# Spreading router work in the layer kernel: logits copy to the Scalar engine, bf16 mask and combine-weight parts to GpSimd, no forced flush of routing steps

A Trainium2 kernel in raw Bass, reviewed for correctness before it was run.

## The reference

~~~python
import numpy as np
import jax
import jax.numpy as jnp
def _softmax(x, axis=-1):
    return jax.nn.softmax(x, axis=axis)
def _gelu(x):
    return jax.nn.gelu(x, approximate=True)
def _silu(x):
    return jax.nn.silu(x)
def _sigmoid(x):
    return jax.nn.sigmoid(x)
def _layernorm(x, axis=-1, eps=1e-05):
    m = jnp.mean(x, axis=axis, keepdims=True)
    v = jnp.var(x, axis=axis, keepdims=True)
    return (x - m) / jnp.sqrt(v + eps)
def _scatter_add(tgt, idx, src, axis=0):
    return tgt.at[idx].add(src)
def _segment_sum(src, seg, n):
    return jax.ops.segment_sum(src, seg, n)
kernel_name = 'mk_prb_d1_jaxref_r4_4b33e9'
def setup_inputs(seed: int=0):
    np.random.seed(seed)
    _w = jnp.asarray
    def _L0_attn_setup():
        import jax, jax.numpy as jnp
        import numpy as np
        GAMMA = 0.96875
        key = jax.random.key(seed)
        kx, kq, kk, kv = jax.random.split(key, 4)
        B, T, D = (4, 512, 256)
        x = jax.random.normal(kx, (B, T, D), dtype=jnp.float32)
        Wq = jax.random.normal(kq, (D, D), dtype=jnp.float32) * (1.0 / np.sqrt(D))
        Wk = jax.random.normal(kk, (D, D), dtype=jnp.float32) * (1.0 / np.sqrt(D))
        Wv = jax.random.normal(kv, (D, D), dtype=jnp.float32) * (1.0 / np.sqrt(D))
        return {'x': x, 'Wq': Wq, 'Wk': Wk, 'Wv': Wv}
    _L0_attn_in = _L0_attn_setup()
    def _L0_ffn_setup():
        import jax, jax.numpy as jnp
        import numpy as np
        B, S, H = (1, 512, 256)
        E, K = (16, 4)
        G, TG = (4, 2)
        I_MOE = 128
        N_SH = 2
        SCALE = 2.5
        def _mlp(x, gw, uw, dw):
            return jax.nn.silu(x @ gw.T) * (x @ uw.T) @ dw.T
        def _route(x2d, router_weight, e_bias):
            T = x2d.shape[0]
            scores = jax.nn.sigmoid(x2d @ router_weight.T)
            sc = scores + e_bias[None, :]
            group_scores = jnp.sum(jax.lax.top_k(sc.reshape(T, G, E // G), 2)[0], axis=-1)
            _, gidx = jax.lax.top_k(group_scores, TG)
            gmask = jnp.zeros((T, G), sc.dtype).at[jnp.arange(T)[:, None], gidx].set(1.0)
            smask = jnp.repeat(gmask, E // G, axis=1)
            masked = jnp.where(smask > 0, sc, 0.0)
            _, tidx = jax.lax.top_k(masked, K)
            tw = jnp.take_along_axis(scores, tidx, axis=1)
            tw = tw / (jnp.sum(tw, axis=-1, keepdims=True) + 1e-20)
            tw = tw * SCALE
            return (tidx, tw)
        def _moe_forward(hidden_states, router_weight, e_bias, gate_w, up_w, down_w, sh_gate_w, sh_up_w, sh_down_w):
            orig_shape = hidden_states.shape
            x = hidden_states.reshape(-1, H)
            T = x.shape[0]
            tidx, tw = _route(x, router_weight, e_bias)
            g = jnp.einsum('th,eih->tei', x, gate_w)
            u = jnp.einsum('th,eih->tei', x, up_w)
            h = jax.nn.silu(g) * u
            yo = jnp.einsum('tei,ehi->teh', h, down_w)
            combine = jnp.zeros((T, E), tw.dtype).at[jnp.arange(T)[:, None], tidx].add(tw)
            routed = jnp.einsum('te,teh->th', combine, yo)
            shared = _mlp(hidden_states.reshape(-1, H), sh_gate_w, sh_up_w, sh_down_w)
            return (routed + shared).reshape(orig_shape)
        key = jax.random.key(seed)
        ks = jax.random.split(key, 9)
        s = 0.02
        return {'hidden_states': jax.random.normal(ks[0], (B, S, H), jnp.float32), 'router_weight': jax.random.normal(ks[1], (E, H), jnp.float32) * s, 'e_bias': jnp.zeros((E,), jnp.float32), 'gate_w': jax.random.normal(ks[2], (E, I_MOE, H), jnp.float32) * s, 'up_w': jax.random.normal(ks[3], (E, I_MOE, H), jnp.float32) * s, 'down_w': jax.random.normal(ks[4], (E, H, I_MOE), jnp.float32) * s, 'sh_gate_w': jax.random.normal(ks[5], (N_SH * I_MOE, H), jnp.float32) * s, 'sh_up_w': jax.random.normal(ks[6], (N_SH * I_MOE, H), jnp.float32) * s, 'sh_down_w': jax.random.normal(ks[7], (H, N_SH * I_MOE), jnp.float32) * s}
    _L0_ffn_in = _L0_ffn_setup()
    _d = {'L0_attn_x': _L0_attn_in['x'], 'L0_attn_Wq': _L0_attn_in['Wq'], 'L0_attn_Wk': _L0_attn_in['Wk'], 'L0_attn_Wv': _L0_attn_in['Wv'], 'L0_ffn_router_weight': _L0_ffn_in['router_weight'], 'L0_ffn_e_bias': _L0_ffn_in['e_bias'], 'L0_ffn_gate_w': _L0_ffn_in['gate_w'], 'L0_ffn_up_w': _L0_ffn_in['up_w'], 'L0_ffn_down_w': _L0_ffn_in['down_w'], 'L0_ffn_sh_gate_w': _L0_ffn_in['sh_gate_w'], 'L0_ffn_sh_up_w': _L0_ffn_in['sh_up_w'], 'L0_ffn_sh_down_w': _L0_ffn_in['sh_down_w']}
    _x0 = _d['L0_attn_x']
    _d['L0_attn_x'] = jax.random.normal(jax.random.fold_in(jax.random.key(seed), 1), (4, 2048, 256), dtype=_x0.dtype)
    del _x0
    return _d
def reference(L0_attn_x, L0_attn_Wq, L0_attn_Wk, L0_attn_Wv, L0_ffn_router_weight, L0_ffn_e_bias, L0_ffn_gate_w, L0_ffn_up_w, L0_ffn_down_w, L0_ffn_sh_gate_w, L0_ffn_sh_up_w, L0_ffn_sh_down_w):
    def _L0_attn_ref(x, Wq, Wk, Wv):
        import jax, jax.numpy as jnp
        import numpy as np
        GAMMA = 0.96875
        B, T, _ = x.shape
        D = Wq.shape[1]
        Q = jnp.einsum('bti,id->btd', x, Wq)
        K = jnp.einsum('bti,id->btd', x, Wk)
        V = jnp.einsum('bti,id->btd', x, Wv)
        gamma = jnp.asarray(GAMMA, x.dtype)
        m = jnp.einsum('btd,bt->td', K, V.sum(axis=-1))
        def step(s, mt):
            s_new = gamma * s + mt
            return (s_new, s_new)
        _, states = jax.lax.scan(step, jnp.zeros((D,), x.dtype), m[1:])
        S = jnp.concatenate([states[:1], states], axis=0)
        S = S.reshape(-1, T).T
        return S[None, :, :] * Q
    def _L0_ffn_ref(hidden_states, router_weight, e_bias, gate_w, up_w, down_w, sh_gate_w, sh_up_w, sh_down_w):
        import jax, jax.numpy as jnp
        import numpy as np
        B, S, H = (1, 512, 256)
        E, K = (16, 4)
        G, TG = (4, 2)
        I_MOE = 128
        N_SH = 2
        SCALE = 2.5
        def _mlp(x, gw, uw, dw):
            return jax.nn.silu(x @ gw.T) * (x @ uw.T) @ dw.T
        def _route(x2d, router_weight, e_bias):
            T = x2d.shape[0]
            scores = jax.nn.sigmoid(x2d @ router_weight.T)
            sc = scores + e_bias[None, :]
            group_scores = jnp.sum(jax.lax.top_k(sc.reshape(T, G, E // G), 2)[0], axis=-1)
            _, gidx = jax.lax.top_k(group_scores, TG)
            gmask = jnp.zeros((T, G), sc.dtype).at[jnp.arange(T)[:, None], gidx].set(1.0)
            smask = jnp.repeat(gmask, E // G, axis=1)
            masked = jnp.where(smask > 0, sc, 0.0)
            _, tidx = jax.lax.top_k(masked, K)
            tw = jnp.take_along_axis(scores, tidx, axis=1)
            tw = tw / (jnp.sum(tw, axis=-1, keepdims=True) + 1e-20)
            tw = tw * SCALE
            return (tidx, tw)
        def _moe_forward(hidden_states, router_weight, e_bias, gate_w, up_w, down_w, sh_gate_w, sh_up_w, sh_down_w):
            orig_shape = hidden_states.shape
            x = hidden_states.reshape(-1, H)
            T = x.shape[0]
            tidx, tw = _route(x, router_weight, e_bias)
            g = jnp.einsum('th,eih->tei', x, gate_w)
            u = jnp.einsum('th,eih->tei', x, up_w)
            h = jax.nn.silu(g) * u
            yo = jnp.einsum('tei,ehi->teh', h, down_w)
            combine = jnp.zeros((T, E), tw.dtype).at[jnp.arange(T)[:, None], tidx].add(tw)
            routed = jnp.einsum('te,teh->th', combine, yo)
            shared = _mlp(hidden_states.reshape(-1, H), sh_gate_w, sh_up_w, sh_down_w)
            return (routed + shared).reshape(orig_shape)
        return _moe_forward(hidden_states, router_weight, e_bias, gate_w, up_w, down_w, sh_gate_w, sh_up_w, sh_down_w)
    x = L0_attn_x
    xn = _layernorm(x, axis=-1)
    x = x + _L0_attn_ref(xn, L0_attn_Wq, L0_attn_Wk, L0_attn_Wv) + _L0_ffn_ref(xn, L0_ffn_router_weight, L0_ffn_e_bias, L0_ffn_gate_w, L0_ffn_up_w, L0_ffn_down_w, L0_ffn_sh_gate_w, L0_ffn_sh_up_w, L0_ffn_sh_down_w)
    return x
_drawn_inputs = setup_inputs
def setup_inputs(seed=0):
    import zlib
    import numpy as np
    out = dict(_drawn_inputs(seed))
    spreads = {'L0_ffn_e_bias': (0.0, 0.8)}
    factors = {'L0_ffn_router_weight': 8.0,
     'L0_ffn_gate_w': 8.0,
     'L0_ffn_up_w': 8.0,
     'L0_ffn_down_w': 8.0,
     'L0_ffn_sh_gate_w': 8.0,
     'L0_ffn_sh_up_w': 8.0,
     'L0_ffn_sh_down_w': 8.0}
    for name, (base, spread) in spreads.items():
        noise = np.random.default_rng([zlib.crc32(name.encode()), seed]).standard_normal(out[name].shape)
        drawn = base * np.exp(spread * noise) if base else spread * noise
        out[name] = jnp.asarray(drawn.astype(out[name].dtype))
    for name, factor in factors.items():
        out[name] = (out[name] * factor).astype(out[name].dtype)
    return out
~~~

## The kernel before

This version passed the check below.

Parts that the change does not touch are left out, as marked.

~~~python
from contextlib import ExitStack
import concourse.bass as bass
from concourse import mybir
ALU = mybir.AluOpType
ACT = mybir.ActivationFunctionType
AX_X = mybir.AxisListType.X
F32 = mybir.dt.float32
F32R = mybir.dt.float32r
BF16 = mybir.dt.bfloat16
I32 = mybir.dt.int32
P = 128
GAMMA = 0.96875
LN_EPS = 1e-5
TOP_GROUPS = 2
TOP_EXPERTS = 4
ROUTE_SCALE = 2.5
class Program:
    def __init__(self, new_semaphore):
        self.new_semaphore = new_semaphore
        self.sems = {}
        self.steps = {e: [] for e in ("sync", "scalar", "vector", "gpsimd", "tensor")}
        self.waited = {e: {} for e in self.steps}
    def sem(self, name):
        if name not in self.sems:
            self.sems[name] = [self.new_semaphore(name), 0]
        return self.sems[name]
    def wait(self, engine, *tokens):
        for name, value in [t for t in tokens if t is not None]:
            if self.waited[engine].get(name, 0) < value:
                self.waited[engine][name] = value
                handle = self.sem(name)[0]
                self.steps[engine].append(lambda e, handle=handle, value=value: e.wait_ge(handle, value))
    def do(self, engine, name, instruction, *tokens, by=1):
        self.wait(engine, *tokens)
        entry = self.sem(name)
        entry[1] += by
        self.steps[engine].append(lambda e, h=entry[0]: instruction(e).then_inc(h, by))
        return (name, entry[1])
    def more(self, engine, instruction, *tokens):
        self.wait(engine, *tokens)
        self.steps[engine].append(instruction)
    def dma(self, engine, slot, out, in_, *tokens):
# ... lines 43 to 48 left out
def layer_kernel(nc, x, wq, wk, wv, router, bias, experts, out):
    B, T, D = x.shape
    KC = D // P
    NE = router.shape[1]
    F = P
    NU = experts.shape[0]
    NSH = NU - NE
    WN = experts.shape[2]
    GATE, UP, DOWN = 0, KC * F, 2 * KC * F
    NG = T // P
    GT = B * P
    RG = 4
    EG = 4
    EPG = NE // EG
    RT = RG * B
    RC = NE + 2
    SG = 2
    x_tiles = x.rearrange("b (g p) d -> g p b d", p=P)
    out_tiles = out.rearrange("b (g p) d -> g p b d", p=P)
    xt_dram = nc.dram_tensor("xn_transposed", [NG, P, KC * GT], F32, kind="Internal").ap()
    xs_dram = nc.dram_tensor("x_plus_shared", [NG, P, B * D], F32, kind="Internal").ap()
    with ExitStack() as ctx:
        def sb(name, shape, dt=F32):
            return ctx.enter_context(nc.sbuf_tensor(name, shape, dt))
        def bank(name, shape):
            return ctx.enter_context(nc.psum_tensor(name, shape, F32))
# ... lines 75 to 92 left out
        NZ = 32
        zeros16 = sb("zeros16", [1, P], BF16)
        XR = 4
# ... lines 96 to 127 left out
        chosen = sb("chosen", [P, RT, NE])
        chosen16 = sb("chosen16", [P, RT * NE], BF16)
        combine16 = sb("combine16", [P, NG * B, 3 * NE], BF16)
        counts = sb("counts", [1, NG * NE], I32)
# ... lines 132 to 139 left out
        prog = Program(lambda name: ctx.enter_context(nc.semaphore(name)))
        do, more, dma, wait = prog.do, prog.more, prog.dma, prog.wait
        def flat(ap):
            return ap.rearrange("p a b -> p (a b)")
        def past(tokens, g):
            return tokens[g] if g >= 0 else None
        z = do("gpsimd", "c_pool", lambda e: e.memset(ident[:, :], 0.0))
        const = {}
        const["ident"] = do("gpsimd", "c_pool", lambda e: e.affine_select(
            out=ident[:, :], in_=ident[:, :], compare_op=ALU.not_equal, fill=1.0, base=0,
            pattern=[[-1, P]], channel_multiplier=1), z)
        do("gpsimd", "c_pool", lambda e: e.memset(minus_half[:, :], -0.5))
        do("gpsimd", "c_pool", lambda e: e.memset(gamma_col[:, :], GAMMA))
        z = do("gpsimd", "c_pool", lambda e: e.memset(pick[:, :], 0.0))
        for k in range(3):
            z = do("gpsimd", "c_pool", lambda e, k=k: e.affine_select(
                out=pick[:, :], in_=pick[:, :], compare_op=ALU.not_equal, fill=1.0, base=-k * NE,
                pattern=[[-1, NE]], channel_multiplier=1), z)
        z = do("gpsimd", "c_pool", lambda e: e.memset(earlier[:, :, :], 0.0))
        for i in range(1, EG):
            z = do("gpsimd", "c_pool", lambda e, i=i: e.memset(earlier[:, i, 0:i], 1.0), z)
        z = do("gpsimd", "c_pool", lambda e: e.memset(restart[:, :, :], 1.0))
        z = do("gpsimd", "c_pool", lambda e: e.memset(restart[:, :, 0:1], 0.0), z)
        do("gpsimd", "c_pool", lambda e: e.memset(ones16[:, :], 1.0))
        z = do("gpsimd", "c_pool", lambda e: e.memset(zeros16[:, :], 0.0))
        const["all"] = z
        const["ident16"] = do("scalar", "c_act", lambda e: e.copy(ident16[:, :], ident[:, :]), const["ident"])
        def split(landed, raw, hi, lo, free=(), engine="gpsimd"):
            h = do("scalar", "w_hi", lambda e: e.copy(hi, raw), landed, *free)
            l = do(engine, "w_lo_" + engine, lambda e: e.tensor_tensor(lo, raw, hi.bitcast(F32), ALU.subtract),
                   landed, h, *free)
            return [h, l]
        def unit_slot(u):
            return u if u < NE else NE - NSH + (u - NE)
        unit_ready = {}
        staging = flat(state[:, :, :])
        staged = [0]
        def stage(n):
            staged[0] += n
            return staging[:, staged[0] - n:staged[0]]
        def split_unit(u, landed, raw, free=(), engine="gpsimd"):
            s = unit_slot(u) * WN
            unit_ready[u] = split(landed, raw, w_hi[:, s:s + WN], w_lo[:, s:s + WN], free, engine)
        x_loaded, xn_done, t_done, xt_done, xh_done, xl_done, xt_stored = {}, {}, {}, {}, {}, {}, {}
        moments, norm_ready = {}, {}
        xs_added, xs_stored, lg_done, vs_done, y_done, yt_done = {}, {}, {}, {}, {}, {}
        yh_done, yl_done, scanned, routed, score_done = {}, {}, {}, {}, {}
        last = {}
        def A_load(g):
            x_loaded[g] = dma("sync", f"x{g % XR}", xr[:, g % XR, :, :], x_tiles[g], past(xs_stored, g - XR))
        def A_moments(g):
            s, r = g % XR, g % 2
            for b in range(B):
                bn = do("vector", "bn", lambda e, b=b: e.bn_stats(stat[:, b, :], xr[:, s, b, :]),
                        x_loaded[g], last.get("aggr"))
            for b in range(B):
                ag = do("vector", "bn", lambda e, b=b: e.bn_aggr(mean_var[:, r, b, :], stat[:, b, :]), bn,
                        past(norm_ready, g - 2))
            last["aggr"] = ag
            moments[g] = ag
        def A_rstd(g):
            r, ag = g % 2, moments[g]
            ve = do("gpsimd", "rstd", lambda e: e.tensor_scalar(
                var_eps[:, :], mean_var[:, r, :, 1], LN_EPS, None, ALU.add), ag, last.get("rstd"))
            do("gpsimd", "rstd", lambda e: e.tensor_scalar(neg_mean[:, :], mean_var[:, r, :, 0], -1.0, None, ALU.mult))
            rs = do("gpsimd", "rstd", lambda e: e.tensor_tensor(
                rstd[:, r, :], var_eps[:, :], minus_half[:, :], ALU.pow), ve, const["all"],
                past(xn_done, g - 2))
            last["rstd"] = norm_ready[g] = do("gpsimd", "rstd", lambda e: e.tensor_tensor(
                shift[:, r, :], neg_mean[:, :], rstd[:, r, :], ALU.mult), rs)
        def A_xn(g):
            s, r = g % XR, g % 2
            for b in range(B):
                xn_done[g] = do("scalar", "xn", lambda e, b=b: e.activation(
                    xn[:, r, b, :], xr[:, s, b, :], ACT.Identity, bias=shift[:, r, b:b + 1], scale=rstd[:, r, b:b + 1]),
                    norm_ready[g], past(y_done, g - 2), past(t_done, g - 2))
        def A_transpose(g):
            r = g % 2
            wait("tensor", const["ident"], xn_done[g], past(xt_done, g - 1))
            for c in range(KC):
                for b in range(B):
# ... lines 221 to 226 left out
        def A_keep(g):
            r = g % 2
            xt_done[g] = do("scalar", "xt", lambda e: e.copy(xt[:, r, :], flat(tq_ps[:, :, :])),
                            t_done[g], past(xt_stored, g - 2), past(xl_done, g - 2))
            xt_stored[g] = dma("sync", f"xts{r}", xt_dram[g], xt[:, r, :], xt_done[g])
        def A_split(g, free):
            r = g % 2
            xh_done[g] = do("scalar", "xh", lambda e: e.copy(xh[:, r, :], xt[:, r, :]), xt_done[g], *free)
            engine = "vector" if g == 0 else "gpsimd"
            xl_done[g] = do(engine, "xl_" + engine, lambda e: e.tensor_tensor(
                xl[:, r, :], xt[:, r, :], xh[:, r, :].bitcast(F32), ALU.subtract), xh_done[g], *free)
        def parts(hi_l, lo_l, hi_r, lo_r):
            return ((hi_l, hi_r), (hi_l, lo_r), (lo_l, hi_r))
        def A_logits(g):
            r = g % 2
            wait("tensor", xh_done[g], xl_done[g], last.get("rps_read"), *router_ready)
            for b in range(B):
                col = b * 2 * RC
                for c in range(KC):
                    tok = slice(c * GT + b * P, c * GT + (b + 1) * P)
                    more("tensor", lambda e, b=b, c=c, tok=tok, col=col: e.matmul(
                        r_ps[:, col:col + 2 * RC], xh[:, r, tok], rw_parts[:, c, :], start=(c == 0), stop=False,
                        skip_group_check=True))
                    f = lambda e, b=b, c=c, tok=tok, col=col: e.matmul(
                        r_ps[:, col:col + RC], xl[:, r, tok], rw_parts[:, c, 0:RC], start=False,
                        stop=(c == KC - 1), skip_group_check=True)
                    if (b, c) == (B - 1, KC - 1):
                        lg_done[g] = do("tensor", "lg", f)
                    else:
                        more("tensor", f)
        def A_logits_out(g):
            lg = logits[:, g % RG, :].rearrange("p (b r) -> p b r", r=RC)
            ps = r_ps[:, 0:B * 2 * RC].rearrange("p (b k r) -> p k b r", k=2, r=RC)
            hi = do("vector", "lgc", lambda e: e.tensor_copy(lg, ps[:, 0]),
                    lg_done[g], past(score_done, g // RG - 1))
            vs_done[g] = do("vector", "lgc", lambda e: e.tensor_tensor(lg, lg, ps[:, 1], ALU.add), hi)
            last["rps_read"] = vs_done[g]
        def A_values(g):
            r = g % 2
            v = lambda b: logits[:, g % RG, b * RC + NE:b * RC + NE + 1]
            t = do("vector", "y", lambda e: e.tensor_scalar(y[:, :], xn[:, r, 0, :], v(0), None, ALU.mult),
                   vs_done[g], past(yt_done, g - 1))
            for b in range(1, B):
                t = do("vector", "y", lambda e, b=b: e.scalar_tensor_tensor(
                    y[:, :], xn[:, r, b, :], v(b), y[:, :], ALU.mult, ALU.add), t)
            y_done[g] = t
        def A_y_transpose(g):
            wait("tensor", y_done[g], last.get("mps_read"))
            for c in range(KC):
                f = lambda e, c=c: e.transpose(m_ps[:, c * P:(c + 1) * P], y[:, c * P:(c + 1) * P], ident[:, :])
                if c == KC - 1:
                    yt_done[g] = do("tensor", "yt", f)
                else:
                    more("tensor", f)
        def A_y_split(g):
            half = slice((g % SG) * P, (g % SG + 1) * P)
            ps = m_ps[:, 0:D].rearrange("p (c t) -> p c t", c=KC)
            yh_done[g] = do("scalar", "yh", lambda e: e.copy(yh[:, :, half], ps), yt_done[g], last.get("m"))
            yl_done[g] = do("vector", "yl", lambda e: e.tensor_tensor(
                yl[:, :, half], ps, yh[:, :, half].bitcast(F32), ALU.subtract), yh_done[g], last.get("m"))
            last["mps_read"] = yl_done[g]
        def A_scan(g):
            wait("tensor", yh_done[g], yl_done[g], *wk_ready)
            n = SG * P
            for c in range(KC):
# ... lines 292 to 303 left out
            for c in range(KC):
                a = 1 if t0 == 0 else 0
                init = 0.0 if t0 == 0 else state[:, c, t0 - 1:t0]
                s = do("vector", "scan", lambda e, c=c, a=a, init=init: e.tensor_tensor_scan(
                    state[:, c, t0 + a:t0 + n], gamma_col[:, :].broadcast_to([P, n - a]), m_ps[:, c * n + a:(c + 1) * n], init,
                    ALU.mult, ALU.add), last["m"], last.get(f"scan{c}"), const["all"], *staging_free)
                last[f"scan{c}"] = s
            if t0 == 0:
                s = do("vector", "scan", lambda e: e.tensor_copy(state[:, :, 0:1], state[:, :, 1:2]), s)
            last["mps_read"] = last["scan"] = s
        def A_unit(q, s):
            r, w = q % 2, unit_slot(NE + s) * WN
            for name, ps, base, free in (("gate", gate_ps, GATE, last.get("silu")), ("up", up_ps, UP, last.get("hid"))):
                wait("tensor", xh_done[q], xl_done[q], free, *unit_ready[NE + s])
                k = 0
                for c in range(KC):
                    ws = slice(w + base + c * F, w + base + (c + 1) * F)
                    xs = slice(c * GT, (c + 1) * GT)
                    for l, m in parts(w_hi[:, ws], w_lo[:, ws], xh[:, r, xs], xl[:, r, xs]):
                        f = lambda e, l=l, m=m, k=k, ps=ps: e.matmul(ps[:, :], l, m, start=(k == 0), stop=(k == 3 * KC - 1))
                        k += 1
                        if k == 3 * KC:
# ... lines 326 to 329 left out
        def A_hidden():
            prev_hid, prev_down = last.get("hid"), last.get("down")
            last["silu"] = do("scalar", "silu", lambda e: e.activation(gated[:, :], gate_ps[:, :], ACT.Silu),
                              last["gate"], prev_hid)
            last["hid"] = do("vector", "hid", lambda e: e.tensor_tensor(hid[:, :], gated[:, :], up_ps[:, :], ALU.mult),
                             last["silu"], last["up"], last.get("hh"), last.get("hl"))
        def A_hidden_split(prev_down):
            last["hh"] = do("scalar", "hh", lambda e: e.copy(hid_hi[:, :], hid[:, :]), last["hid"], prev_down)
            last["hl"] = do("gpsimd", "hl", lambda e: e.tensor_tensor(
                hid_lo[:, :], hid[:, :], hid_hi[:, :].bitcast(F32), ALU.subtract), last["hh"], prev_down)
        def down_products(e, w, first):
            for b in range(B):
# ... lines 342 to 344 left out
                    ins = e.matmul(y_ps[:, b // 2, col], l, m, start=(first and b % 2 == 0 and k == 0),
                                   stop=(k == 2), skip_group_check=True)
            return ins
        def A_down(q, s):
            w = unit_slot(NE + s) * WN + DOWN
            last["down"] = do("tensor", "down", lambda e: down_products(e, slice(w, w + D), s == 0),
                              last["hh"], last["hl"], last.get("y_read"))
        def A_add_shared(q):
            xs_added[q] = do("vector", "xs", lambda e: e.tensor_tensor(
                xr[:, q % XR, :, :].rearrange("p b d -> p (b d)"),
                xr[:, q % XR, :, :].rearrange("p b d -> p (b d)"), flat(y_ps[:, :, :]), ALU.add),
                last["down"], xn_done[q])
            last["y_read"] = xs_added[q]
            xs_stored[q] = dma("sync", f"xss{q % XR}", xs_dram[q], flat(xr[:, q % XR, :, :]), xs_added[q])
        def A_route(n):
            cols = RT * NE
            lg = logits[:, :, :].rearrange("p g (b r) -> p (g b) r", r=RC)[:, :, 0:NE]
            score_done[n] = do("scalar", "score", lambda e: e.activation(score[:, :, :], lg, ACT.Sigmoid),
                               vs_done[RG * n + RG - 1], last.get("routed"))
            t = score_done[n]
            yield
            def v(f, *tokens):
                return do("vector", "route", f, *tokens)
            sc, sb3 = flat(score[:, :, :]), biased[:, :, :]
            t = v(lambda e: e.tensor_tensor(sb3, score[:, :, :], bias_all[:, :].unsqueeze(1).broadcast_to([P, RT, NE]), ALU.add),
                  t, last.get("routed"), bias_ready)
            yield
            pairs = biased[:, :, :].rearrange("p t (h k) -> p (t h) k", k=2)
            ph, pl = flat(pair_hi[:, :, :]), flat(pair_lo[:, :, :])
            v(lambda e: e.tensor_tensor(ph, pairs[:, :, 0], pairs[:, :, 1], ALU.max), t)
            yield
            t = v(lambda e: e.tensor_tensor(pl, pairs[:, :, 0], pairs[:, :, 1], ALU.min))
            yield
            v(lambda e: e.tensor_tensor(g_a[:, :], pair_hi[:, :, 0], pair_hi[:, :, 1], ALU.min), t)
            yield
            t = v(lambda e: e.tensor_tensor(g_b[:, :], pair_lo[:, :, 0], pair_lo[:, :, 1], ALU.max))
            yield
            t = v(lambda e: e.tensor_tensor(g_a[:, :], g_a[:, :], g_b[:, :], ALU.max), t)
            yield
            t = v(lambda e: e.tensor_tensor(g_b[:, :], pair_hi[:, :, 0], pair_hi[:, :, 1], ALU.max), t)
            yield
            t = v(lambda e: e.tensor_tensor(g_score[:, :], g_a[:, :], g_b[:, :], ALU.add), t)
            yield
            gj = g_score[:, :].rearrange("p (t j) -> p t j", j=EG).unsqueeze(2).broadcast_to([P, RT, EG, EG])
# ... lines 389 to 394 left out
            yield
            t = v(lambda e: e.tensor_tensor(ra4, ra4, earlier[:, :, :].unsqueeze(1).broadcast_to([P, RT, EG, EG]), ALU.mult), t, const["all"])
            yield
            t = v(lambda e: e.tensor_tensor(r_a[:, :], r_a[:, :], r_b[:, :], ALU.max), t)
# ... lines 399 to 410 left out
                yield
            fourth = top8[:, :, TOP_EXPERTS - 1:TOP_EXPERTS].broadcast_to([P, RT, NE])
            a3 = r_a[:, :].rearrange("p (t k) -> p t k", k=NE)
            b3 = r_b[:, :].rearrange("p (t k) -> p t k", k=NE)
            v(lambda e: e.tensor_tensor(a3, masked, fourth, ALU.is_gt), t8)
            yield
            t = v(lambda e: e.tensor_tensor(b3, masked, fourth, ALU.is_equal))
            yield
            v(lambda e: e.tensor_reduce(t_a[:, :], a3, AX_X, ALU.add), t)
            yield
            t = v(lambda e: e.tensor_tensor_scan(r_c[:, :], flat(restart[:, :, :]), r_b[:, :], 0.0, ALU.mult, ALU.add), t)
            yield
            t = v(lambda e: e.tensor_tensor(masked, masked, t_a[:, :].unsqueeze(2).broadcast_to([P, RT, NE]), ALU.add), t)
            yield
            t = v(lambda e: e.scalar_tensor_tensor(r_c[:, :], r_c[:, :], float(TOP_EXPERTS), r_b[:, :], ALU.is_le, ALU.mult), t)
            yield
            t = v(lambda e: e.tensor_tensor(flat(chosen[:, :, :]), r_a[:, :], r_c[:, :], ALU.add), t)
            yield
            v(lambda e: e.tensor_copy(chosen16[:, :], flat(chosen[:, :, :])), t, last.get("count"))
            yield
            t = v(lambda e: e.tensor_tensor(r_a[:, :], sc, flat(chosen[:, :, :]), ALU.mult))
            yield
            last["chosen16"] = t
            t = v(lambda e: e.tensor_reduce(t_a[:, :], a3, AX_X, ALU.add), t)
            yield
            t = v(lambda e: e.tensor_scalar(t_a[:, :], t_a[:, :], 1e-20, None, ALU.add), t)
            yield
            t = v(lambda e: e.reciprocal(t_a[:, :], t_a[:, :]), t)
            yield
            t = v(lambda e: e.scalar_tensor_tensor(a3, a3, ROUTE_SCALE, t_a[:, :].unsqueeze(2).broadcast_to([P, RT, NE]), ALU.mult, ALU.mult), t)
            yield
            part = lambda k: combine16[:, n * RT:(n + 1) * RT, k * NE:(k + 1) * NE]
            t = v(lambda e: e.tensor_copy(part(0), a3), t)
            yield
            t = v(lambda e: e.tensor_tensor(a3, a3, part(0), ALU.subtract), t)
            yield
            t = v(lambda e: e.tensor_copy(part(1), a3), t)
            yield
            t = v(lambda e: e.tensor_tensor(part(2), a3, part(1), ALU.subtract), t)
            yield
            last["routed"] = t
            count = r_ps[0:1, 0:cols]
            last["count"] = do("tensor", "count", lambda e: e.matmul(count, ones16[:, 0:1], chosen16[:, :], start=True, stop=True),
                               last["chosen16"], last.get("rps_read"), const["all"])
            t = v(lambda e: e.tensor_reduce(
                r_b[0:1, 0:RG * NE].rearrange("p (g k) -> p g k", k=NE),
                count.rearrange("p (g b k) -> p g k b", b=B, k=NE), AX_X, ALU.add), last["count"], t)
            yield
            last["rps_read"] = t
            t = v(lambda e: e.tensor_copy(counts[0:1, n * RG * NE:(n + 1) * RG * NE], r_b[0:1, 0:RG * NE]), t)
            last["routed"] = routed[n] = t
        xt_loaded, xs_loaded, bh, bl, ct_ps, ct_done, q_done, flushed = {}, {}, {}, {}, {}, {}, {}, {}
        sq_done, sq_added, y_added, stored, cleared = {}, {}, {}, {}, {}
        def B_load(g):
            xt_loaded[g] = dma("sync", f"bxt{g % 2}", xt[:, g % 2, :], xt_dram[g], xt_stored[g],
                               *([bh[g - 2], bl[g - 2]] if g >= 2 else
                                 [xt_stored[NG - 2 + g], xh_done[NG - 2 + g], xl_done[NG - 2 + g]]))
            xs_loaded[g] = dma("sync", f"bx{g % XR}", flat(xr[:, g % XR, :, :]), xs_dram[g], xs_stored[g],
                               *([stored[g - XR]] if g >= XR else [xs_stored[NG - XR + g]]),
                               *(unit_ready[NE - 1] if g == SPARE else []))
        def B_split(g):
            free = [q_done[g - 1]] if g >= 2 else [units_done[NG - 2 + g], lg_done[NG - 2 + g]]
            bh[g] = do("scalar", "bxh", lambda e: e.copy(xh[:, g % 2, :], xt[:, g % 2, :]), xt_loaded[g], *free)
            bl[g] = do("gpsimd", "bxl", lambda e: e.tensor_tensor(
                xl[:, g % 2, :], xt[:, g % 2, :], xh[:, g % 2, :].bitcast(F32), ALU.subtract), bh[g], *free)
        def B_combine(g):
            wait("tensor", last["rps_read"], routed[g // RG], const["ident16"])
            for b in range(B):
                f = lambda e, b=b: e.matmul(r_ps[0:3 * NE, b * P:(b + 1) * P], combine16[:, g * B + b, :],
                                            ident16[:, :], start=True, stop=True)
                if b == B - 1:
                    ct_ps[g] = do("tensor", "ctp", f)
                else:
                    more("tensor", f)
            ct_done[g] = do("scalar", "ct", lambda e: e.copy(ct[:, g % 2, :], r_ps[0:3 * NE, :]), ct_ps[g], past(q_done, g - 1))
            last["rps_read"] = ct_done[g]
        def B_query(g):
            wait("tensor", bh[g], bl[g], sq_done[g - 1] if g > 0 else xt_done[NG - 1], *wq_ready)
            for b in range(B):
                for c in range(KC):
                    tok = slice(c * GT + b * P, c * GT + (b + 1) * P)
                    for k, (l, w) in enumerate(parts(xh[:, g % 2, tok], xl[:, g % 2, tok], wq_hi[:, c, :], wq_lo[:, c, :])):
                        f = lambda e, l=l, w=w, b=b, c=c, k=k: e.matmul(
                            tq_ps[:, b // 2, b % 2 * D:(b % 2 + 1) * D], l, w, start=(c == 0 and k == 0),
                            stop=(c == KC - 1 and k == 2))
# ... lines 496 to 499 left out
        def new_sem(name):
            return ctx.enter_context(nc.semaphore(name))
        cb_s, gate_s, up_s, silu_s, comb_s, hid_s, hh_s, hl_s, down_s = (
            new_sem("u_" + n) for n in ("combine_ps", "gate", "up", "silu", "weighted", "hid", "hh", "hl", "down"))
        ENG = ("tensor", "scalar", "vector")
        regs = {e: {} for e in ENG}
        raised_by = {"tensor": (cb_s, gate_s, up_s, down_s), "scalar": (silu_s,), "vector": (comb_s, hh_s, hid_s, hl_s)}
        def start(name):
            def f(e):
                r = regs[name]
                r["count"] = [e.alloc_register(f"{name}_c{i}") for i in range(NE)]
                for k in ("done", "next") + (("prev", "have") if name == "tensor" else ()):
                    r[k] = e.alloc_register(f"{name}_{k}")
# ... lines 513 to 523 left out
        rw_loaded = dma("sync", "rw", rw[:, :, 0:NE], rows(router))
        bias_ready = dma("sync", "bias", bias_all[:, :], bias.unsqueeze(0).broadcast_to([P, NE]))
        chunks = lambda a: a.rearrange("p (c n) -> p c n", c=KC)
        wv_raw = stage(KC * D)
# ... lines 528 to 535 left out
        A_rstd(0)
        rz = do("vector", "rwz", lambda e: e.memset(rw[:, :, NE + 1:RC], 0.0))
        rs = do("vector", "rwz", lambda e: e.tensor_reduce(rw[:, :, NE:NE + 1], chunks(wv_raw), AX_X, ALU.add), wv_loaded)
        rh = do("scalar", "rwh", lambda e: e.copy(rw_parts[:, :, 0:RC], rw[:, :, :]), rw_loaded, rs)
        A_xn(0)
        A_moments(1)
        A_rstd(1)
        rl = do("vector", "rwl", lambda e: e.tensor_tensor(
            rw_parts[:, :, RC:2 * RC], rw[:, :, :], rw_parts[:, :, 0:RC].bitcast(F32), ALU.subtract), rw_loaded, rs, rh)
        router_ready = [rh, rl]
        def split_first_weights():
            for i in range(NSH):
                split_unit(NE + i, shared_landed[i], shared_raw[i], engine="vector")
            k = split(wk_landed, wk_raw, flat(wk_hi[:, :, :]), flat(wk_lo[:, :, :]), engine="vector")
            q = split(wq_landed, wq_raw, flat(wq_hi[:, :, :]), flat(wq_lo[:, :, :]), engine="vector")
            return k, q
        early_units = NE - NSH
        SPARE = 2
        route_steps = []
        def route(steps):
            for _ in range(steps):
                if route_steps and next(route_steps[0], "end") == "end":
                    route_steps.pop()
        units_done, unit_landed = {}, {}
        for g in range(NG + 2):
            if g <= early_units:
                unit_landed[g] = dma("sync", "w_raw", w_raw[:, :], experts[g], *unit_ready.get(g - 1, ()))
            q = g - 1
            if g < NG:
                A_transpose(g)
                A_keep(g)
            if 0 <= q < NG:
                A_unit(q, 0)
            if g < NG:
                A_split(g, [past(units_done, g - 2), past(lg_done, g - 2)])
            elif g == NG:
                B_load(0)
                B_load(1)
                B_split(0)
            if g == 0:
                wk_ready, wq_ready = split_first_weights()
                staging_free = [rs] + unit_ready[NE] + unit_ready[NU - 1] + wk_ready + wq_ready
            if 0 <= q < NG:
                A_hidden()
                A_y_transpose(q)
            prev_down = last.get("down")
            if 1 <= q <= NG:
                A_down(q - 1, 1)
# ... lines 584 to 591 left out
            if 0 <= q < NG:
                A_hidden_split(last.get("down"))
            if 0 < g and g + 1 < NG:
                A_rstd(g + 1)
# ... lines 596 to 598 left out
            if g <= NG:
                route(6)
            if g < early_units:
                split_unit(g, unit_landed[g], w_raw[:, :])
            if 0 <= q < NG:
                A_unit(q, 1)
                units_done[q] = last["up"]
                A_hidden()
            if g + 1 < NG:
                A_xn(g + 1)
            if 0 <= q < NG:
                A_down(q, 0)
                A_hidden_split(last["down"])
            if g <= NG:
                route(9)
            if g < NG:
                A_logits(g)
                A_logits_out(g)
                A_values(g)
                if g % RG == RG - 1:
                    route(1000)
                    route_steps.append(A_route(g // RG))
            elif g == NG:
                B_combine(0)
                B_query(0)
        spare = flat(xr[:, SPARE, :, :])[:, 0:WN]
        last_landed = dma("sync", "w_last", spare, experts[NE - 1], xs_stored[NG - XR + SPARE])
        wait("tensor", last["silu"], last["hid"], last["mps_read"])
        for u in range(early_units):
            wait("tensor", *unit_ready[u])
        wait("scalar", last["hid"], last["down"], last["hl"])
        wait("vector", last["hh"], last["hl"], last["down"], last["scan"], y_done[NG - 1], t_done[NG - 1])
        def begin_units(g):
            for name in ENG:
                wait(name, routed[g // RG])
                prog.raw(name, lambda e, r=regs[name]: e.load(r["count"], counts[0:1, g * NE:(g + 1) * NE]))
            prog.raw("tensor", lambda e: e.reg_mov(regs["tensor"]["have"], 0))
        def unit(g, u):
            for name, body in (("tensor", tensor_unit), ("scalar", scalar_unit), ("vector", vector_unit)):
                def f(e, r=regs[name], body=body):
                    with e.If_ne(r["count"][u], 0):
                        body(e, r, g, u, e.snap(r["done"]), e.snap(r["next"]))
                        e.reg_add(r["done"], r["done"], 1)
                        e.reg_add(r["next"], r["next"], 1)
                prog.raw(name, f)
        def B_attend(g):
            t0 = g * P
            s = state[:, (t0 % D) // P, t0 // D::T // D].unsqueeze(1).broadcast_to([P, B, D])
            q = flat(tq_ps[:, :, :]).rearrange("p (b d) -> p b d", b=B)
            sq_done[g] = do("vector", "sq", lambda e: e.tensor_tensor(sq, q, s, ALU.mult), q_done[g], past(sq_added, g - 1))
            xg = flat(xr[:, g % XR, :, :])
            sq_added[g] = do("gpsimd", "sqa", lambda e: e.tensor_tensor(xg, xg, flat(sq), ALU.add), sq_done[g], xs_loaded[g])
        def B_finish(g):
            xg = flat(xr[:, g % XR, :, :])
            y_added[g] = do("vector", "ya", lambda e: e.tensor_tensor(xg, xg, flat(y_ps[:, :, :]), ALU.add),
                            flushed[g], sq_added[g])
            stored[g] = dma("sync", f"out{g % XR}", out_tiles[g], xr[:, g % XR, :, :], y_added[g])
        def B_clear(g):
            cleared[g] = do("vector", "clear", lambda e: e.memset(flat(y_ps[:, :, :]), 0.0),
                            past(y_added, g - 1), last["y_read"])
        def down_dynamic(e, r, done, g, between=None):
            at = e.snap(r["prev"], min_val=DOWN, max_val=(NE - 1) * WN + DOWN)
# ... lines 661 to 673 left out
        def tensor_unit(e, r, g, u, done, nxt):
# ... lines 675 to 677 left out
            w = u * WN
            def inward(ps, base, sem):
                k = 0
                for c in range(KC):
                    ws = slice(w + base + c * F, w + base + (c + 1) * F)
                    xs = slice(c * GT, (c + 1) * GT)
                    for l, m in parts(w_hi[:, ws], w_lo[:, ws], xh[:, g % 2, xs], xl[:, g % 2, xs]):
                        ins = e.matmul(ps[:, :], l, m, start=(k == 0), stop=(k == 3 * KC - 1))
                        k += 1
                ins.then_inc(sem, 1)
# ... lines 688 to 712 left out
        def vector_unit(e, r, g, u, done, nxt):
# ... lines 714 to 723 left out
            e.wait_ge(hid_s, nxt)
            e.tensor_tensor(hid_lo[:, :], hid[:, :], hid_hi[:, :].bitcast(F32), ALU.subtract).then_inc(hl_s, 1)
        for g in range(NG):
            wait("tensor", bh[g], bl[g], ct_done[g])
            B_attend(g)
            if g > 0:
# ... lines 730 to 734 left out
            for u in range(NE):
# ... lines 736 to 738 left out
                if (g, u) == (0, 5):
                    split_unit(NE - 1, last_landed, spare, [last["down"]])
                if g < RG:
                    route(1)
            if g + 2 < NG:
                B_load(g + 2)
# ... lines 745 to 748 left out
        B_finish(NG - 1)
        wait("sync", *[stored[g] for g in range(NG - XR, NG)])
        block = ctx.enter_context(nc.Block())
        @block.sync
# ... lines 753 to 755 left out
        def _(e):
            prog.run("scalar", e)
        @block.vector
        def _(e):
            prog.run("vector", e)
        @block.gpsimd
        def _(e):
            prog.run("gpsimd", e)
        @block.tensor
        def _(e):
            prog.run("tensor", e)
def kernel(L0_attn_x, L0_attn_Wq, L0_attn_Wk, L0_attn_Wv, L0_ffn_router_weight, L0_ffn_e_bias, L0_ffn_gate_w,
# ... lines 768 to 772 left out
    D = x.shape[-1]
    E, F, _ = L0_ffn_gate_w.shape
    NSH = L0_ffn_sh_gate_w.shape[0] // F
    KC = D // P
# ... lines 777 to 795 left out
    args = [nc.dram_tensor(n, a.shape, mybir.dt.from_np(a.dtype), kind="ExternalInput").ap() for n, a in arrays.items()]
    out = nc.dram_tensor("out", x.shape, F32, kind="ExternalOutput").ap()
# ... lines 798 to 801 left out
~~~

## The change

The change takes load off the Vector engine while routing is interleaved with the main loop. The first half of the logits evacuation goes to the Scalar engine. The bf16 copy of the expert mask and the three-way bf16 split of the combine weights go to GpSimd. The end of routing becomes a pair of tokens, one for the counts and one for the parts. The forced `route(1000)` is dropped, so routing steps drain from a queue in order.

~~~diff
--- before.py
+++ after.py
@@ -256,10 +256,10 @@
                         more("tensor", f)
         def A_logits_out(g):
             lg = logits[:, g % RG, :].rearrange("p (b r) -> p b r", r=RC)
             ps = r_ps[:, 0:B * 2 * RC].rearrange("p (b k r) -> p k b r", k=2, r=RC)
-            hi = do("vector", "lgc", lambda e: e.tensor_copy(lg, ps[:, 0]),
-                    lg_done[g], past(score_done, g // RG - 1))
+            hi = do("scalar", "lg_hi", lambda e: e.copy(lg, ps[:, 0]),
+                    lg_done[g], past(score_done, g // RG - 1), past(y_done, g - RG))
             vs_done[g] = do("vector", "lgc", lambda e: e.tensor_tensor(lg, lg, ps[:, 1], ALU.add), hi)
             last["rps_read"] = vs_done[g]
         def A_values(g):
             r = g % 2
@@ -359,16 +359,16 @@
         def A_route(n):
             cols = RT * NE
             lg = logits[:, :, :].rearrange("p g (b r) -> p (g b) r", r=RC)[:, :, 0:NE]
             score_done[n] = do("scalar", "score", lambda e: e.activation(score[:, :, :], lg, ACT.Sigmoid),
-                               vs_done[RG * n + RG - 1], last.get("routed"))
+                               vs_done[RG * n + RG - 1], *last.get("routed", ()))
             t = score_done[n]
             yield
             def v(f, *tokens):
                 return do("vector", "route", f, *tokens)
             sc, sb3 = flat(score[:, :, :]), biased[:, :, :]
             t = v(lambda e: e.tensor_tensor(sb3, score[:, :, :], bias_all[:, :].unsqueeze(1).broadcast_to([P, RT, NE]), ALU.add),
-                  t, last.get("routed"), bias_ready)
+                  t, *last.get("routed", ()), bias_ready)
             yield
             pairs = biased[:, :, :].rearrange("p t (h k) -> p (t h) k", k=2)
             ph, pl = flat(pair_hi[:, :, :]), flat(pair_lo[:, :, :])
             v(lambda e: e.tensor_tensor(ph, pairs[:, :, 0], pairs[:, :, 1], ALU.max), t)
@@ -425,13 +425,13 @@
             t = v(lambda e: e.scalar_tensor_tensor(r_c[:, :], r_c[:, :], float(TOP_EXPERTS), r_b[:, :], ALU.is_le, ALU.mult), t)
             yield
             t = v(lambda e: e.tensor_tensor(flat(chosen[:, :, :]), r_a[:, :], r_c[:, :], ALU.add), t)
             yield
-            v(lambda e: e.tensor_copy(chosen16[:, :], flat(chosen[:, :, :])), t, last.get("count"))
+            last["chosen16"] = do("gpsimd", "chosen16", lambda e: e.tensor_copy(chosen16[:, :], flat(chosen[:, :, :])),
+                                  t, last.get("count"))
             yield
             t = v(lambda e: e.tensor_tensor(r_a[:, :], sc, flat(chosen[:, :, :]), ALU.mult))
             yield
-            last["chosen16"] = t
             t = v(lambda e: e.tensor_reduce(t_a[:, :], a3, AX_X, ALU.add), t)
             yield
             t = v(lambda e: e.tensor_scalar(t_a[:, :], t_a[:, :], 1e-20, None, ALU.add), t)
             yield
@@ -439,27 +439,24 @@
             yield
             t = v(lambda e: e.scalar_tensor_tensor(a3, a3, ROUTE_SCALE, t_a[:, :].unsqueeze(2).broadcast_to([P, RT, NE]), ALU.mult, ALU.mult), t)
             yield
             part = lambda k: combine16[:, n * RT:(n + 1) * RT, k * NE:(k + 1) * NE]
-            t = v(lambda e: e.tensor_copy(part(0), a3), t)
-            yield
-            t = v(lambda e: e.tensor_tensor(a3, a3, part(0), ALU.subtract), t)
-            yield
-            t = v(lambda e: e.tensor_copy(part(1), a3), t)
-            yield
-            t = v(lambda e: e.tensor_tensor(part(2), a3, part(1), ALU.subtract), t)
-            yield
-            last["routed"] = t
+            p = t
+            for f in (lambda e: e.tensor_copy(part(0), a3),
+                      lambda e: e.tensor_tensor(a3, a3, part(0), ALU.subtract),
+                      lambda e: e.tensor_copy(part(1), a3),
+                      lambda e: e.tensor_tensor(part(2), a3, part(1), ALU.subtract)):
+                p = do("gpsimd", "part", f, p)
+                yield
             count = r_ps[0:1, 0:cols]
             last["count"] = do("tensor", "count", lambda e: e.matmul(count, ones16[:, 0:1], chosen16[:, :], start=True, stop=True),
                                last["chosen16"], last.get("rps_read"), const["all"])
-            t = v(lambda e: e.tensor_reduce(
+            last["rps_read"] = t = v(lambda e: e.tensor_reduce(
                 r_b[0:1, 0:RG * NE].rearrange("p (g k) -> p g k", k=NE),
                 count.rearrange("p (g b k) -> p g k b", b=B, k=NE), AX_X, ALU.add), last["count"], t)
             yield
-            last["rps_read"] = t
             t = v(lambda e: e.tensor_copy(counts[0:1, n * RG * NE:(n + 1) * RG * NE], r_b[0:1, 0:RG * NE]), t)
-            last["routed"] = routed[n] = t
+            last["routed"] = routed[n] = [t, p]
         xt_loaded, xs_loaded, bh, bl, ct_ps, ct_done, q_done, flushed = {}, {}, {}, {}, {}, {}, {}, {}
         sq_done, sq_added, y_added, stored, cleared = {}, {}, {}, {}, {}
         def B_load(g):
             xt_loaded[g] = dma("sync", f"bxt{g % 2}", xt[:, g % 2, :], xt_dram[g], xt_stored[g],
@@ -473,9 +470,9 @@
             bh[g] = do("scalar", "bxh", lambda e: e.copy(xh[:, g % 2, :], xt[:, g % 2, :]), xt_loaded[g], *free)
             bl[g] = do("gpsimd", "bxl", lambda e: e.tensor_tensor(
                 xl[:, g % 2, :], xt[:, g % 2, :], xh[:, g % 2, :].bitcast(F32), ALU.subtract), bh[g], *free)
         def B_combine(g):
-            wait("tensor", last["rps_read"], routed[g // RG], const["ident16"])
+            wait("tensor", last["rps_read"], *routed[g // RG], const["ident16"])
             for b in range(B):
                 f = lambda e, b=b: e.matmul(r_ps[0:3 * NE, b * P:(b + 1) * P], combine16[:, g * B + b, :],
                                             ident16[:, :], start=True, stop=True)
                 if b == B - 1:
@@ -554,9 +551,9 @@
         route_steps = []
         def route(steps):
             for _ in range(steps):
                 if route_steps and next(route_steps[0], "end") == "end":
-                    route_steps.pop()
+                    route_steps.pop(0)
         units_done, unit_landed = {}, {}
         for g in range(NG + 2):
             if g <= early_units:
                 unit_landed[g] = dma("sync", "w_raw", w_raw[:, :], experts[g], *unit_ready.get(g - 1, ()))
@@ -615,9 +612,8 @@
                 A_logits(g)
                 A_logits_out(g)
                 A_values(g)
                 if g % RG == RG - 1:
-                    route(1000)
                     route_steps.append(A_route(g // RG))
             elif g == NG:
                 B_combine(0)
                 B_query(0)
@@ -629,9 +625,9 @@
         wait("scalar", last["hid"], last["down"], last["hl"])
         wait("vector", last["hh"], last["hl"], last["down"], last["scan"], y_done[NG - 1], t_done[NG - 1])
         def begin_units(g):
             for name in ENG:
-                wait(name, routed[g // RG])
+                wait(name, *routed[g // RG])
                 prog.raw(name, lambda e, r=regs[name]: e.load(r["count"], counts[0:1, g * NE:(g + 1) * NE]))
             prog.raw("tensor", lambda e: e.reg_mov(regs["tensor"]["have"], 0))
         def unit(g, u):
             for name, body in (("tensor", tensor_unit), ("scalar", scalar_unit), ("vector", vector_unit)):
~~~

## The check

The check is the build for the chip, then a run in the instruction-level simulator with its race detector on. The run must end, and the outputs must be finite and agree with the reference within bounds. The ways it can end:

A. it passes
B. a data race: two accesses to the same memory (SBUF, PSUM or DRAM) that nothing orders, a PSUM bank conflict among them
C. a semaphore race: a wait that different increments can meet, or an increment or clear that is not ordered with a wait and can change what the wait sees
D. deadlock or hang: instructions wait on each other for ever, whether the build finds the cycle, the simulator stops, or the run times out
E. NaN or inf turns up in an output or on the way
F. wrong values: finite, but they differ from the reference by more than the check allows
G. a read of memory that was never written or still holds another tile's data, or an access out of bounds
H. the build refuses the kernel: no space, an operand or instruction that the hardware rules do not allow, or a check of the builder such as low-precision accumulation
I. the chip stops the program with an error

## The review, before the run

**Logits.** `lg_hi` on Scalar writes slot `g % RG`.
- Among the earlier readers of the slot are the Sigmoid (`past(score_done, g // RG - 1)`) and `A_values` (`past(y_done, g - RG)`). Both are now waited for.
- The Vector add waits for `hi`, so the two PSUM reads of `r_ps` are in sequence. `last["rps_read"] = vs_done[g]` covers both reads for the next matmul. Safe.

**Step budget without `route(1000)`.** Nine yields stand before the left-out group ranking, and about seven more come before the top-8 loop. That loop yields once per row, presumably for RT = 16 rows. Eighteen yields follow it.
- The total is about 50 yields and one closing call.
- Each trip gives 6 + 9 steps, so four trips give 60, and a pass ends before the next one is appended.
- `score_done[n]` is set by the first step of the next trip, before `A_logits_out` looks it up. `pop(0)` sees one generator.
- The last pass gets 15 steps at g = 16 and 64 more in groups 0..3, before `routed[3]` is needed by `B_combine(12)`. Safe.

**Parts on GpSimd.** The chain `p = do("gpsimd", "part", f, p)` starts from the Vector token of the weights in `a3`, and each link waits for the one before.
- After this chain, `r_a` is rewritten only in the next pass, after `biased` has waited for `*last.get("routed", ())`, which contains `p`.
- `B_combine` and `begin_units` unpack both tokens.
- `f` is bound as an argument of `do`, so there is no late-binding fault.

**`chosen16`.** GpSimd waits for `t` and for `last.get("count")`. The count matmul waits for `last["chosen16"]`. The next write of `chosen` is ordered through count, the reduce and `routed`. Safe.

**`rps_read`.** It is now set before the yield rather than after it, which is tighter than before.

**Deadlock.** Every token refers to an instruction emitted earlier, so the emission order is a valid schedule. No cycle was found.

**Least trusted place: the instruction after the moved copy.** The Vector stream used to be:
1. `chosen = r_a + r_c`, token `t`
2. the copy to `chosen16`, waiting for `t`
3. `r_a = sc * chosen`, with no tokens

Step 3 needed no token because step 2 had already put `wait_ge(route, t)` into the Vector stream. Now `do("gpsimd", "chosen16", ..., t, last.get("count"))` puts that wait into GpSimd's stream only.

`t = v(lambda e: e.tensor_tensor(r_a[:, :], sc, flat(chosen[:, :, :]), ALU.mult))` still has no tokens. If the write of `chosen` raises `route` to k, Vector has waited for only k − 1, the token of the `r_c` instruction.

Two pairs are therefore unordered:
- the read of `chosen` against the write just issued (read after write);
- the write of `r_a` against the previous instruction's read of `r_a` (write after read).

By the count above, `chosen` is step 39 and the multiply step 41. Both fall in one `route(9)` batch (steps 37 to 45), so the two instructions are adjacent on Vector. In that batch, no Vector wait in between follows from the write of `chosen`.

Queue order is no substitute. The Trainium skill's page "VectorE: DVE Perf Modes" says that the drain between Vector instructions does not make a same-engine read after write safe, and that AWS's compiler treats one as needing a semaphore. The kernel obeys this elsewhere: the scan's `tensor_copy` waits for `s`, each `A_values` step waits for `t`, and `vector_unit` waits for `hid_s`. A strict race detector should report this pair in the first routing pass.

Values would probably still agree if the simulator executes Vector in order, so a race report is the likely first failure.

Chances: A 9, B 84, C 1, D 1, E 1, F 1, G 1, H 2, I 0.

Forecast: B

## The result

The version failed with a data race.

~~~text
RaceCondition: Single-core race (core 0)
READ(chosen) without proper synchronization with prior op WRITE(chosen) which is DVE instruction #170, but this READ is only synchronized with DVE instructions through #169.
Prior Instruction I-4588 : DVE TensorTensor wait:S[route]>=37 out=[dt.float32@chosen_set:[[256, 128], [1, 256]]] in=[dt.float32@r_a_set:[[256, 128], [1, 256]], dt.float32@r_c_set:[[256, 128], [1, 256]]] op=AluOpType.add  update:S[route]++1
Current Instruction I-4589 : DVE TensorTensor out=[dt.float32@r_a_set:[[256, 128], [1, 256]]] in=[dt.float32@score_set:[[256, 128], [1, 256]], dt.float32@chosen_set:[[256, 128], [1, 256]]] op=AluOpType.mult  update:S[route]++1
~~~

## The repair

A later version passed the same check. Against the failing version:

~~~diff
--- before.py
+++ after.py
@@ -423,19 +423,19 @@
             t = v(lambda e: e.tensor_tensor(masked, masked, t_a[:, :].unsqueeze(2).broadcast_to([P, RT, NE]), ALU.add), t)
             yield
             t = v(lambda e: e.scalar_tensor_tensor(r_c[:, :], r_c[:, :], float(TOP_EXPERTS), r_b[:, :], ALU.is_le, ALU.mult), t)
             yield
             t = v(lambda e: e.tensor_tensor(flat(chosen[:, :, :]), r_a[:, :], r_c[:, :], ALU.add), t)
             yield
             last["chosen16"] = do("gpsimd", "chosen16", lambda e: e.tensor_copy(chosen16[:, :], flat(chosen[:, :, :])),
                                   t, last.get("count"))
             yield
-            t = v(lambda e: e.tensor_tensor(r_a[:, :], sc, flat(chosen[:, :, :]), ALU.mult))
+            t = v(lambda e: e.tensor_tensor(r_a[:, :], sc, flat(chosen[:, :, :]), ALU.mult), t)
             yield
             t = v(lambda e: e.tensor_reduce(t_a[:, :], a3, AX_X, ALU.add), t)
             yield
             t = v(lambda e: e.tensor_scalar(t_a[:, :], t_a[:, :], 1e-20, None, ALU.add), t)
             yield
             t = v(lambda e: e.reciprocal(t_a[:, :], t_a[:, :]), t)
             yield
             t = v(lambda e: e.scalar_tensor_tensor(a3, a3, ROUTE_SCALE, t_a[:, :].unsqueeze(2).broadcast_to([P, RT, NE]), ALU.mult, ALU.mult), t)
             yield
~~~

## Why

The fault is a lost wait. Before the change, the Vector stream held three instructions in this order:

1. `e.tensor_tensor(flat(chosen[:, :, :]), r_a[:, :], r_c[:, :], ALU.add)`, whose token is `t`;
2. `v(lambda e: e.tensor_copy(chosen16[:, :], ...), t, last.get("count"))`;
3. `t = v(lambda e: e.tensor_tensor(r_a[:, :], sc, flat(chosen[:, :, :]), ALU.mult))`, with no token.

The third had no wait of its own. It was ordered because the second waited for `t` on the same engine. In `Program.wait`, `self.steps[engine].append(...)` puts a wait into the stream of the named engine only. Once the second instruction became `do("gpsimd", "chosen16", ...)`, the wait for `t` went into GpSimd's stream. The multiply on Vector kept its empty token list.

The numbers agree. `do` raises `route` by one per instruction and returns the cumulative value. The prior instruction in the message adds `r_a` and `r_c` into `chosen` and carries `wait:S[route]>=37`. So the `r_c` instruction before it has token 37, and the write of `chosen` takes `route` to 38. The multiply (`op=AluOpType.mult`, reading `score` and `chosen`, writing `r_a`) prints no wait at all. Vector has therefore confirmed only up to 37. In the checker's numbering, the write of `chosen` is DVE instruction #170 and the read is synchronised through #169. A value as low as 37 on a semaphore that never restarts places this in the first routing pass.

The same missing wait leaves a second pair open: the prior instruction reads `r_a`, and the multiply overwrites it. The message names only `chosen`. Whether the checker would have reported `r_a` on its own is not shown.

The repair changes one line. It appends `t` to the multiply:

`t = v(lambda e: e.tensor_tensor(r_a[:, :], sc, flat(chosen[:, :, :]), ALU.mult), t)`

At that point `t` is still the write of `chosen`, because the GpSimd copy stores its token in `last["chosen16"]` and does not rebind `t`. The value Vector has already waited for is 37, below 38, so `wait` emits a real `wait_ge` for 38. Completion of the add now precedes the multiply. That settles the read of `chosen` and also the overwrite of `r_a`. This is a cure, not a silenced check. GpSimd may read `chosen` at the same time as the multiply, which is harmless since both only read.

The later version passed with everything else in the change kept. The logits copy on Scalar, the `"part"` chain, the list `[t, p]` unpacked by its readers, `route_steps.pop(0)` and the removal of `route(1000)` therefore needed no change. The `chosen16` copy could stay on GpSimd with its own tokens: its move took the wait away, and the follower's new token put it back.

The evidence does not settle whether the simulator's values would have been right without the detector. No values were shown for the failing version.

## On a chip

Harm is possible: the Trainium skill's page "VectorE: DVE Perf Modes" reports that back-to-back Vector instructions without a semaphore can read stale data, a tail read of the tile just written among the measured cases. A stale `chosen` would give wrong routing weights with no error. The exact shape here, a full 256-column read in the order of the write, is not among the cases that page measures, so whether it would go wrong is not shown.

## The review in hindsight

The review chose the right letter and named the right pair. The step that decided it was to ask what the moved instruction had been doing for its neighbour: "Step 3 needed no token because step 2 had already put `wait_ge(route, t)` into the Vector stream."

It then checked that no other Vector wait stood between the two. It predicted that Vector would have waited for k − 1, which the message confirms as 37 against the 38 that the write of `chosen` produces. Its count that `chosen` is step 39 fits too: the first step is the Sigmoid on Scalar, which does not raise `route`, so step 39 is the 38th increment.

It also refused to accept queue order as ordering on one engine. It named the overwrite of `r_a` as well, which the message does not mention and the repair also covers. No real flaw shows.

## What to carry to other kernels

When an instruction moves to another engine, its waits move with it. Look at the instructions that stay behind on the old engine, those with an empty token list first but the others too, and find for each operand which wait in that same stream ordered it. If the moved instruction supplied that wait and no other wait covers it, the follower needs a wait of its own, on that token or on one that follows from it, or, for a producer on its own engine, an explicit drain. For a read after a write, program order on the Vector engine is not a substitute, on the chip or in the eyes of the race detector.
